# A change to a kernel

A Trainium2 kernel in raw Bass. Each change is traced through the code before it is run; then its result is given, and at the end why.

## The inputs

From the reference program:

~~~python
kernel_name = 'mk_flamingo_gated_d1_seqx_r2_c4f081'
~~~

The reference program's inputs, by name, type and shape:

~~~text
x: float32 [8, 100, 1024]
ctx_512: float32 [8, 722, 256]
g_xattn: float32 [1]
g_ffn: float32 [1]
L0_xattn_Wq: float32 [1024, 1024]
L0_xattn_Wkv_expand: float32 [2048, 256]
L0_xattn_Wout: float32 [1024, 1024]
L0_ffn_w1: float32 [4096, 1024]
L0_ffn_w2: float32 [1024, 4096]
~~~

## The kernel

This version passes the check below. Parts that the changes do not touch are left out, as marked.

~~~python
from contextlib import ExitStack
import concourse.bass as bass
from concourse import mybir
F32 = mybir.dt.float32
BF16 = mybir.dt.bfloat16
F8 = mybir.dt.float8e4
F16 = mybir.dt.float16
I16 = mybir.dt.int16
I32 = mybir.dt.int32
ALU = mybir.AluOpType
ACT = mybir.ActivationFunctionType
AX = mybir.AxisListType
P = 128
B, S, H = 8, 100, 1024
L = 256
HD = 64
F = 4096
N = B * S
HALF = N // 2
HB = B // 2
KC = H // P
# ... lines 22 to 25 left out
Q_MAX = 127.0
BIG = 3.0e38
TINY = 1e-30
EXPONENT = 0x7F800000
TOP = 2.0 ** 14
# ... lines 31 to 37 stand in the diff
REST = N - (TT - 1) * P
NG = P // REST
NPAIR = 4
HW = FC * P // NPAIR
LAST_PAIR = NPAIR * (TT - 1)
WORK = 4 * H
CUT = 3 * P
SIDE = [slice(0, CUT), slice(CUT, N)]
WIDE = N - CUT
def flamingo_layer(nc, x_tok, x_t, ctx_t, wq, wkv, wv, wout, w1, w2, g_attn, g_ffn, out_t):
    with ExitStack() as ctx:
        def sb(name, shape, dt):
            return ctx.enter_context(nc.sbuf_tensor(name, shape, dt))
        def sem(name):
            return ctx.enter_context(nc.semaphore(name))
        def sems(names):
            return [sem(name) for name in names.split()]
        region_x = sb("region_x", [P, KC * N], F32)
        xn_T = region_x[:].bitcast(F16).rearrange("p (s c t) -> p s c t", s=2, c=KC)
        x2_T = region_x[:].rearrange("p (c t) -> p c t", c=KC)
        region_aw = sb("region_aw", [P, max(KC * N + KC * H, 2 * F + FC * WIDE // 2)], F32)
        attn_T = region_aw[:, 0:KC * N].bitcast(F16).rearrange("p (s c t) -> p s c t", s=2, c=KC)
        wout_p = region_aw[:, KC * N:KC * N + KC * H].bitcast(F16).rearrange("p (s o f) -> p s o f", s=2, o=KC)
        wv_all = region_aw[:, 0:LC * H]
        h_rows = region_aw[:, 0:2 * F].rearrange("p (r i m) -> p r i m", r=2, i=NPAIR)
        hq_b = region_aw[:, 2 * F:2 * F + FC * WIDE // 2].bitcast(BF16).rearrange("p (j t) -> p j t", j=FC)
        region_w1 = sb("region_w1", [P, B * H], F32)
        x_rows = region_w1[0:S, :].rearrange("p (b f) -> p b f", b=B)
        w1_q = region_w1[:].bitcast(F8).rearrange("p (j k m) -> p j k m", j=FC, k=KC)
        region_w2 = sb("region_w2", [P, B * H], F32)
# ... lines 68 to 72 left out
        region_h = sb("region_h", [P, FC * CUT // 2], F32)
        q_T = region_h[:, 0:2 * N].rearrange("p (r t) -> p r t", r=2)
        k_T = region_h[:, 2 * N:4 * N].rearrange("p (r t) -> p r t", r=2)
        v_rows = region_h[0:S, 4 * N:4 * N + 2 * B * P].rearrange("p (r b f) -> p r b f", r=2, b=B)
# ... lines 77 to 82 left out
        NSM = 4
        region_q = sb("region_q", [P, KC * N // 2], F32)
        sm = region_q[0:S, 0:NSM * HALF].rearrange("p (r b k) -> p r b k", r=NSM, b=HB)
        pT = region_q[0:S, NSM * HALF:(NSM + 2) * HALF].rearrange("p (r t) -> p r t", r=2)
# ... lines 87 to 90 left out
        region_c = sb("region_c", [P, LC * N], F32)
        ctx_sb = region_c[:].rearrange("p (c t) -> p c t", c=LC)
        stage = sb("stage", [P, NSTAGE, H], F32)
        region_i = sb("region_i", [P, NWI * H], I16)
        wint = region_i[:].rearrange("p (r m) -> p r m", r=NWI)
        hint = wint[:, 2:4]
        region_d = sb("region_d", [P, 2 * P + H // 2], F32)
        diag = region_d[:, 0:2 * P].rearrange("p (r m) -> p r m", r=2)
        hb = [region_c[:, c * H // 2:(c + 1) * H // 2].bitcast(BF16) for c in range(3)]\
            + [region_d[:, 2 * P:].bitcast(BF16)]
        peaks = region_d[:, 0:2 * P].rearrange("p (r m) -> p r m", r=2)
# ... lines 102 to 121 stand in the diff
        gates = sb("gates", [P, 2], F32)
        gt = sb("gt", [P, 2], F32)
        wsum = sb("wsum", [P, 2, NTILE], F32)
        wtot = sb("wtot", [P, 2, 4], F32)
        wm = sb("wm", [P, NJOB + 2], F32)
        wg = sb("wg", [P, NJOB + 2], F32)
        ws = sb("ws", [P, NJOB + 1], F32)
        wi = sb("wi", [P, NJOB + 1], F32)
        pair = [ctx.enter_context(nc.psum_tensor(f"pair{i}", [P, 1024], F32)) for i in range(2)]
        bank = [p[:, i * 512:(i + 1) * 512] for p in pair for i in range(2)]
        bank += [ctx.enter_context(nc.psum_tensor(f"bank{i}", [P, 512], F32))[:, 0:512] for i in range(4, 8)]
        x_in = [sem(f"x_in{b}") for b in range(B)]
# ... lines 134 to 139 left out
        stage_in = [sem(f"stage_in{r}") for r in range(NSTAGE)]
        consts_made, dve_own, pool_own, act_own, gate_done = sems("consts_made dve_own pool_own act_own gate_done")
        ln1_act, ln1_var, ln1_sd, ln1_ready, x_normed = sems("ln1_act ln1_var ln1_sd ln1_ready x_normed")
        x_normed_pool, tr1_done, xn_hi, xn_lo = sems("x_normed_pool tr1_done xn_hi xn_lo")
        wv_in, v_ws, peaks_made, peak_found, ws_done = sems("wv_in v_ws peaks_made peak_found ws_done")
        w_hi, w_lo = sems("w_hi w_lo")
        proj_done, qk_out, v_out, scores_done, min_done = sems("proj_done qk_out v_out scores_done min_done")
        exp_done, rcp_done, normed, p_turned, pT_out, pv_done = sems("exp_done rcp_done normed p_turned pT_out pv_done")
        attn_out, attn_lo = sems("attn_out attn_lo")
        abs_done, mag_done, sums_done, tot_done, scale_done, w_int = sems("abs_done mag_done sums_done tot_done scale_done w_int")
        w_quant, w_sign = sems("w_quant w_sign")
        o_done, x2_out, x2_turned, mean_done, xc_done = sems("o_done x2_out x2_turned mean_done xc_done")
        ln2_var, ln2_root, k_done, xi_done, xb_done = sems("ln2_var ln2_root k_done xi_done xb_done")
# ... lines 153 to 159 stand in the diff
        MAX_V = (NJOB, "M", 0)
        job_slot = {4 * (c - 2): c for c in range(2, KC)} | {9 + 2 * o: KC + o for o in range(KC)}
        slot_units = {-2: [(0, "K", 0), (0, "K", 1), (0, "M", 0), (0, "V", 0), (0, "V", 1)],
                      -1: [(0, "Q", 0), (1, "M", 0), (0, "Q", 1)]}
        for c in range(1, KC):
# ... lines 165 to 169 left out
        slot_units[MEAN_SLOT].append(SUM_W1)
# ... lines 171 to 187 left out
        NUMBER = {u: n for n, u in enumerate(unit_order)}
        reader = {"K": qk_out, "Q": qk_out, "V": v_out, "S": scale_done, "M": peak_found}
# ... lines 190 to 193 left out
        def projected(e, unit):
            e.wait_ge(proj_done, NUMBER[unit] + 1)
        ORDER = [0, 1] + [job_slot[t] for t in sorted(job_slot)]
        AT = {job: n for n, job in enumerate(ORDER)}
        def job_data(job):
# ... lines 199 to 201 left out
            return wout_raw[:, o % 3], wout_p[:, :, o], wout_in[o % 3], 16 * (o // 3 + 1)
        NT = 4 * NTILE
        FIRST_ROUND = MEAN_SLOT + 1
        FFN_SLOT = 47
        def slot_of(n):
            p, k = divmod(n, NTILE)
# ... lines 208 to 214 stand in the diff
            p, k = divmod(n, NTILE)
            return LOADS[p] + k - (NSTAGE if p % 2 else 0)
        def tile_of(k):
            return (k - NSTAGE) % NTILE
        tiles_of = {}
        for n in range(NT):
            tiles_of.setdefault(slot_of(n), []).append(n)
        LAST_SLOT = slot_of(NT - 1)
        def tiles_rounded(s):
            return [n // (2 * NTILE) * NTILE + n % NTILE for n in tiles_of.get(s, []) if n // NTILE % 2]
        def stage_tile(n):
            return stage[:, load_of(n) % NSTAGE, :]
        def stage_wait(e, n):
            e.wait_ge(stage_in[load_of(n) % NSTAGE], 16 * (load_of(n) // NSTAGE + 1))
        def abs_by_dve(t):
            return t % 2 == 1 and slot_of(t // NTILE * NTILE + t) < NGROUP
        def measured(e, t):
            e.wait_ge(mag_done if abs_by_dve(t) else abs_done, sum(abs_by_dve(v) == abs_by_dve(t) for v in range(t + 1)))
        def stage_free(e, n):
            load = load_of(n) - NSTAGE
            if load < 0:
                return
            w, i = divmod(load, 2 * NTILE - NSTAGE)
            if i < NTILE - NSTAGE:
                measured(e, w * NTILE + i)
            else:
                e.wait_ge(w_int, w * NTILE + i - (NTILE - NSTAGE) + 1)
        def by_dve(t):
            return t % 2 == 0
        def quantised(e, t):
            e.wait_ge(w_quant if by_dve(t) else w_sign, sum(by_dve(v) == by_dve(t) for v in range(t + 1)))
        def quantised_to(e, last):
            quantised(e, last)
            quantised(e, max(t for t in range(last) if by_dve(t) != by_dve(last)))
# ... lines 249 to 255 stand in the diff
            return w1_q[:, i] if w == 0 else w2_q[:, i // 4, i % 4 * KC:(i % 4 + 1) * KC]
        AT_OUTPUT_PE = {8: [("x2", 0)], 9: [("x2", 1)], 10: [("x2", 2)], 12: [("xq", 0)], 13: [("xq", 1)],
                        14: [("xq", 2)]}
        AT_OUTPUT_DVE = {8: [("stats", 0)], 9: [("stats", 1), ("absmax", 0)],
                         10: [("scales", 0), ("stats", 2), ("absmax", 1)],
# ... lines 261 to 264 left out
        TURN_X2 = {4 * n - 11: n for n in range(3, TT)}
        TURN_XQ = {4 * n - 6: n for n in range(3, TT)}
        SPREAD_E = {LAST_PAIR - 3 + t: t for t in range(4)}
        SPREAD_E_LATE = {0: TT - 3, 1: TT - 2, 4: TT - 1}
        USE = {("xq", n): n for n in range(TT)}
        TURN_H = {FFN_SLOT + 4 * t + 8: t for t in range(TT)}
        def hq_parts(t):
            if t == TT - 1:
                return [(slice(g * REST, (g + 1) * REST), g, slice(WIDE - REST, WIDE)) for g in range(NG)]
            a = t * P - SIDE[t // 3].start
            return [(slice(0, P), 0, slice(a, a + P))]
        def h_moved(e, t, c):
            e.wait_ge(hq_in[c], 16 * sum(len(hq_parts(v)) for v in range(t + 1) if c < chunks(v)))
        def turn_bank(*use):
            return bank[6 + USE[use] % 2].bitcast(BF16)
        def turn_read(e, *use):
            e.wait_ge(turn_out, USE[use] + 1)
        def was_turned(e, *use):
            e.wait_ge(turned, USE[use] + 1)
        def tokens(n):
            return min(P, N - n * P)
        def ln2_rows(n):
# ... lines 287 to 300 stand in the diff
            def load_wq(c):
                if c >= 2:
                    sp.wait_ge(w_lo, AT[c - 2] + 1)
                sp.dma_start(wq_raw[:, c % 2], wq[c]).then_inc(wq_in[c % 2], 16)
# ... lines 305 to 312 left out
            def load_tile(n):
                p, k = divmod(n, NTILE)
                if p % 2 and k < NSTAGE:
                    return
                stage_free(sp, n)
                sp.dma_start(stage_tile(n), (w1, w2)[p // 2][tile_of(k) if p % 2 else k])\
                    .then_inc(stage_in[load_of(n) % NSTAGE], 16)
            def turn_h(t):
                was_turned(sp, "xq", 2 if t < 3 else TT - 1)
                for c in range(chunks(t)):
                    hb_made(sp, t, c)
                    for rows, g, where in hq_parts(t):
                        blocks = slice((c + g) * KC, (c + g + 1) * KC)
                        sp.dma_start_transpose(hq[t > 2][:, blocks, where], hb[c][rows, :]).then_inc(hq_in[c], 16)
# ... lines 327 to 331 left out
            for b in range(4, B):
# ... lines 333 to 338 left out
            for n in range(NSTAGE):
# ... lines 340 to 342 left out
            for s in range(LAST_SLOT + 1):
# ... lines 344 to 354 left out
                for n in tiles_of.get(s, []):
                    if n >= NSTAGE:
# ... lines 357 to 359 left out
            for t in range(4):
                if FFN_SLOT + 4 * t + 8 > LAST_SLOT:
                    turn_h(t)
            sp.wait_ge(d_done, TT)
            for g in range(1, NG):
                sp.dma_start(row[g * REST:(g + 1) * REST, 6, TT - 1:TT], row[0:REST, 6, TT - 1:TT]).then_inc(d6_in, 16)
            for t in range(4, TT):
# ... lines 367 to 372 left out
                        .then_inc(y_out[u % NY], 16)
            for r in range(NY):
                sp.wait_ge(y_out[r], 16 * 2 * KC // NY)
        @block.gpsimd
# ... lines 377 to 390 stand in the diff
                t = p // 2 * NTILE + i
# ... lines 392 to 403 stand in the diff
                pool.wait_ge(ln2_var, n + 1)
                w = tokens(n)
                nc.gpsimd.tensor_tensor(row[0:w, 2, n:n + 1], row[0:w, 0, n:n + 1], minus_half[0:w, 0:1], ALU.pow)\
                    .then_inc(ln2_root, 1)
            def round_h(t):
                pool.wait_ge(s_done, t + 1)
                for c in range(chunks(t)):
                    if t == 0 and c == 0:
                        all_quantised(pool, 0)
# ... lines 413 to 426 stand in the diff
                    nc.gpsimd.tensor_scalar(x_rows[:, b, :], x_rows[:, b, :], tiny[:, 2, b:b + 1], tiny[:, 6, b:b + 1],
                                            ALU.mult, ALU.add).then_inc(x_normed_pool, 1)
            ln1_norm(0)
            ln1_norm(1)
            for s in range(LAST_SLOT + 1):
                if 1 <= s <= NGROUP:
                    g = s - 1
                    pool.wait_ge(rcp_done, g + 1)
                    nc.gpsimd.tensor_tensor(sm[:, g % NSM], sm[:, g % NSM],
                                            srcp[:, g % 2, :].to_broadcast([S, HB, S]), ALU.mult).then_inc(normed, 1)
                if s == FFN_SLOT - 4:
                    for n in range(3):
                        inverse_root(n)
                i = s - FFN_SLOT
                if i > 0 and i % NPAIR == NPAIR - 1:
                    round_h(i // NPAIR)
                if i - 1 in TURN_X2:
                    inverse_root(TURN_X2[i - 1])
                for n in tiles_of.get(s, []):
                    if n // NTILE % 2 == 1:
                        round_tile(n)
            round_h(TT - 1)
        @block.scalar
        def _(act):
            def root(dst, src):
                return nc.scalar.activation(dst, src, ACT.Sqrt)
# ... lines 453 to 463 left out
            def ln1_root(half):
                act.wait_ge(ln1_var, half + 1)
                root(tiny[:, 1, half * HB:(half + 1) * HB], tiny[:, 0, half * HB:(half + 1) * HB]).then_inc(ln1_sd, 1)
            def copy_xn(m):
                half, c = divmod(m, KC)
                act.wait_ge(tr1_done, m + 1)
                nc.scalar.copy(xn_T[:, 0, c, half * HALF:(half + 1) * HALF], bank[3 + m % 5][:, 0:HALF])\
# ... lines 471 to 477 left out
            def copy_unit(c, kind, half):
# ... lines 479 to 481 left out
                src = bank[NUMBER[c, kind, half] % 3][:, 0:HALF]
                t = slice(half * HALF, (half + 1) * HALF)
                if kind == "K":
                    nc.scalar.copy(k_T[:, c % 2, t], src).then_inc(qk_out, 1)
                else:
                    nc.scalar.activation(q_T[:, c % 2, t], src, ACT.Copy, scale=wi[:, c:c + 1]).then_inc(qk_out, 1)
            def sign_tile(t):
                act.wait_ge(w_int, t + 1)
                nc.scalar.activation(quantised_tile(t), wint[:, int_slot(t), :].rearrange("p (k m) -> p k m", k=KC),
                                     ACT.Sign, saturate=False).then_inc(w_sign, 1)
            def abs_tile(n):
                p, i = divmod(n, NTILE)
                stage_wait(act, n)
                if n == 2 * NTILE:
                    all_quantised(act, 0)
                t = p // 2 * NTILE + i
# ... lines 498 to 502 left out
            root(tiny[:, 3, 0:1], ones[0:S, 0:1])
# ... lines 504 to 523 left out
            for s in range(NGROUP + 3):
                if s < NGROUP:
# ... lines 526 to 530 left out
                    for b in range(HB):
                        last = nc.scalar.activation(sm[:, s % NSM, b, :], bank[3 + s % 2][0:S, b * S:(b + 1) * S],
                                                    ACT.Exp, bias=least[:, s % 2, b:b + 1], scale=-1.0,
                                                    accum_out=ssum[:, s % 2, b:b + 1])
                    last.then_inc(exp_done, 1)
                for t in tiles_rounded(s - 1):
                    if not by_dve(t):
                        sign_tile(t)
# ... lines 539 to 541 left out
                if 2 <= s < NGROUP + 2:
# ... lines 543 to 546 left out
                    nc.scalar.copy(pT[:, g % 2, :], bank[5 + g % 2][0:S, 0:HALF]).then_inc(pT_out, 1)
                if 4 <= s < NGROUP + 3 and s % 2 == 0:
# ... lines 549 to 552 left out
                    nc.scalar.activation(attn_T[:, 0, q // 2, (q % 2) * HALF:(q % 2 + 1) * HALF], bank[7][:, 0:HALF],
# ... lines 554 to 556 left out
                for n in tiles_of.get(s, []):
                    if n // NTILE % 2 == 0 and not abs_by_dve(n // (2 * NTILE) * NTILE + n % NTILE):
                        abs_tile(n)
            def centre(n):
                act.wait_ge(mean_done, n + 1)
                if n == 0:
                    act.wait_ge(pv_done, NGROUP)
# ... lines 564 to 569 left out
                for i in range(2):
                    ins = nc.scalar.activation(xc[0:w, i * 512:(i + 1) * 512], bank[4 + i][0:w, :], ACT.Identity,
                                               bias=row[0:w, 7, n:n + 1])
                ins.then_inc(xc_done, 1)
# ... lines 574 to 580 left out
            def copy_xq(n):
                was_turned(act, "xq", n)
                w = tokens(n)
                src = turn_bank("xq", n).rearrange("p (c t) -> p c t", c=KC)[:, :, 0:w]
                nc.scalar.copy(xq_T[:, :, n * P:n * P + w], src).then_inc(turn_out, 1)
            def gelu(i):
                t, c = divmod(i, NPAIR)
                act.wait_ge(f1_done, i + 1)
                act.wait_ge(d_done, t + 1)
                if i == 0:
                    act.wait_ge(o_done, 2 * KC)
                if t >= 2:
                    act.wait_ge(h_int, NPAIR * (t - 1))
                if t == TT - 1:
# ... lines 595 to 600 stand in the diff
                    act.wait_ge(f1_done, LAST_PAIR + 1)
                a, b = ((0, 4 * P), (4 * P, N))[r]
                nc.scalar.copy(e_bc[:, a:b], bank[4 + r][:, 0:b - a]).then_inc(e_out, 1)
            ln2 = {"centre": centre, "round": round_x, "xq": copy_xq}
            for s in range(NGROUP + 3, FFN_SLOT - 3):
# ... lines 606 to 609 left out
            for i in range(LAST_PAIR + 1):
                gelu(i)
                if i in TURN_XQ:
                    copy_xq(TURN_XQ[i])
                if i - 1 in TURN_X2:
                    centre(TURN_X2[i - 1])
                if i - 3 in TURN_X2:
                    round_x(TURN_X2[i - 3])
# ... lines 618 to 623 stand in the diff
        def _(dve):
            count = [0]
            def link(ins):
                count[0] += 1
                ins.then_inc(dve_own, 1)
# ... lines 629 to 641 left out
            def find_peak(unit, first, count):
                projected(dve, unit)
                src = bank[NUMBER[unit] % 3][:, 0:count * P].rearrange("p (r m) -> p r m", r=count)
                nc.vector.tensor_reduce(wg[:, first:first + count], src, AX.X, ALU.max).then_inc(peak_found, 1)
# ... lines 646 to 649 left out
            def scale(job):
# ... lines 651 to 654 left out
                if job < KC:
                    nc.vector.tensor_scalar(wi[:, job:job + 1], g, -HD ** -0.5 / (TOP * XN_SCALE), None, ALU.mult)
                else:
                    if job == KC:
                        dve.wait_ge(gate_done, 1)
                    link(nc.vector.tensor_scalar(wi[:, job:job + 1], g, 1.0 / TOP, wi[:, NJOB:NJOB + 1],
                                                 ALU.mult, ALU.mult))
                    nc.vector.tensor_tensor(wi[:, job:job + 1], wi[:, job:job + 1], gt[:, 0:1], ALU.mult)
# ... lines 663 to 668 left out
            def v_magnitudes():
# ... lines 670 to 674 left out
                for r in range(2):
                    last = nc.vector.tensor_scalar(peaks[:, r, :], ident[:], wm[:, NJOB + r:NJOB + r + 1], None,
                                                   ALU.mult)
                last.then_inc(peaks_made, 1)
            def attn_scale():
# ... lines 680 to 684 left out
                nc.vector.tensor_scalar(wi[:, NJOB:NJOB + 1], g, 1.0 / TOP, None, ALU.mult)
                nc.vector.tensor_scalar(ws[:, NJOB:NJOB + 1], ws[:, NJOB:NJOB + 1], TOP, None, ALU.mult)\
                    .then_inc(v_ws, 1)
            def ln1_stats(b):
                dve.wait_ge(x_in[b], 16)
                for t in range(2):
                    last = nc.vector.bn_stats(bn[:, b, t, :], x_rows[:, b, t * 512:(t + 1) * 512])
                link(last)
                link(nc.vector.bn_aggr(mv[:, b, :], bn[:, b, :, :]))
            def ln1_norm(half):
                hs = slice(half * HB, (half + 1) * HB)
                even, odd = (slice(half * HB + i, (half + 1) * HB, 2) for i in range(2))
                nc.vector.tensor_scalar(tiny[:, 7, even], mv[:, even, 0], -1.0, None, ALU.mult)
                nc.vector.tensor_scalar(tiny[:, 0, even], mv[:, even, 1], LN_EPS, None, ALU.add)
                dve.wait_ge(ln1_act, HB // 2 * (half + 1))
# ... lines 700 to 706 left out
                for b in range(half * HB, (half + 1) * HB, 2):
                    nc.vector.tensor_scalar(x_rows[:, b, :], x_rows[:, b, :], tiny[:, 7, b:b + 1], tiny[:, 2, b:b + 1],
                                            ALU.add, ALU.mult).then_inc(x_normed, 1)
            def xn_low(m):
                half, c = divmod(m, KC)
                t = slice(half * HALF, (half + 1) * HALF)
                dve.wait_ge(xn_hi, m + 1)
                nc.vector.tensor_tensor(xn_T[:, 1, c, t], bank[3 + m % 5][:, 0:HALF], xn_T[:, 0, c, t], ALU.subtract)\
                    .then_inc(xn_lo, 1)
            def copy_v(c, half):
                u = NUMBER[c, "V", half]
# ... lines 718 to 720 left out
                nc.vector.tensor_copy(v_rows[:, c % 2, half * HB:(half + 1) * HB, :],
                                      bank[u % 3][0:S, :].rearrange("p (b f) -> p b f", b=HB)).then_inc(v_out, 1)
            def clip_tile(t):
                dve.wait_ge(w_int, t + 1)
                nc.vector.tensor_scalar(quantised_tile(t), wint[:, int_slot(t), :].rearrange("p (k m) -> p k m", k=KC),
                                        1.0, -1.0, ALU.min, ALU.max, saturate=False).then_inc(w_quant, 1)
            def sum_tile(n):
                p, i = divmod(n, NTILE)
# ... lines 729 to 731 left out
            def sum_columns(w):
                tiles = range(NTILE * w, NTILE * (w + 1))
                measured(dve, max(t for t in tiles if abs_by_dve(t)))
                measured(dve, max(t for t in tiles if not abs_by_dve(t)))
                nc.vector.tensor_reduce(wtot[:, w, 0:1], wsum[:, w, :], AX.X, ALU.add).then_inc(sums_done, 1)
            def finish_scale(w):
                if w == 0:
# ... lines 739 to 745 stand in the diff
                nc.vector.tensor_scalar(wtot[:, w, 3:4], wtot[:, w, 1:2], 1.0 / Q_MAX, None, ALU.mult)\
                    .then_inc(scale_done, 1)
            ln1_stats(0)
            ln1_stats(2)
            dve.wait_ge(consts_made, 4)
# ... lines 751 to 768 left out
            def attn_low(q):
                dve.wait_ge(attn_out, q + 1)
                c, t = q // 2, slice(q % 2 * HALF, (q % 2 + 1) * HALF)
                nc.vector.scalar_tensor_tensor(attn_T[:, 1, c, t], bank[7][:, 0:HALF], ws[:, NJOB:NJOB + 1],
                                               attn_T[:, 0, c, t], ALU.mult, ALU.subtract).then_inc(attn_lo, 1)
            def invert_sums(g):
                dve.wait_ge(exp_done, g + 1)
# ... lines 776 to 778 left out
            for s in range(NGROUP):
# ... lines 780 to 782 left out
                nc.vector.tensor_reduce(least[:, s % 2, :],
                                        bank[3 + s % 2][0:S, 0:HALF].rearrange("p (b k) -> p b k", b=HB),
                                        AX.X, ALU.min).then_inc(min_done, 1)
                for t in tiles_rounded(s - 1):
                    if by_dve(t):
                        clip_tile(t)
                if s >= 5 and s % 2 == 1:
                    attn_low((s - 5) // 2)
                if s == MEAN_SLOT + 1:
                    finish_scale(0)
# ... lines 793 to 805 left out
                for n in tiles_of.get(s, []):
                    if n // NTILE % 2 == 0 and abs_by_dve(n // (2 * NTILE) * NTILE + n % NTILE):
# ... lines 808 to 810 left out
            invert_sums(NGROUP - 1)
            def gated_add(u):
                half, o = divmod(u, KC)
                dve.wait_ge(o_done, u + 1)
# ... lines 815 to 821 stand in the diff
                dve.wait_ge(x2_turned, n + 1)
                w = tokens(n)
                for i in range(2):
                    last = nc.vector.bn_stats(bn2[0:w, n % 2, i, :], bank[4 + i][0:w, :])
                link(last)
                link(nc.vector.bn_aggr(mv2[0:w, n, :], bn2[0:w, n % 2, :, :]))
                nc.vector.tensor_scalar(row[0:w, 7, n:n + 1], mv2[0:w, n, 0:1], -1.0, None, ALU.mult)\
                    .then_inc(mean_done, 1)
                nc.vector.tensor_scalar(row[0:w, 0, n:n + 1], mv2[0:w, n, 1:2], LN_EPS, None, ALU.add)\
                    .then_inc(ln2_var, 1)
            def ln2_absmax(n):
                dve.wait_ge(xc_done, n + 1)
# ... lines 834 to 856 left out
            attn_low(2 * KC - 2)
            for u in range(2 * KC):
                if u == 3:
                    attn_low(2 * KC - 1)
# ... lines 861 to 866 stand in the diff
                last = nc.vector.tensor_reduce(h_part[:, t % 2, c:c + 1], h_rows[:, t % 2, c, :], AX.X, ALU.max,
                                               apply_absolute_value=True)
                link(last)
            def h_scales(t, am):
# ... lines 871 to 879 left out
            def spread_parts():
                t = TT - 1
                nc.vector.tensor_scalar(in_group[:], groups[:], h_part[:, t % 2, 0:1], None, ALU.mult)\
                    .then_inc(parts_made, 1)
            def rest_scales():
                t = TT - 1
                dve.wait_ge(parts_in, 1)
                am = row[:, 4, t:t + 1]
                link(nc.vector.tensor_reduce(am, bank[1][:, 0:NG], AX.X, ALU.max))
                h_scales(t, am)
            def cast_h(t, c):
                dve.wait_ge(h_int, NPAIR * t + c + 1)
                if t:
                    h_moved(dve, t - 1, c)
                nc.vector.tensor_copy(hb[c], hint[:, c % 2]).then_inc(hb_dve, 1)
            def diag_e(t):
                if t >= 2:
                    dve.wait_ge(e_done, t - 1)
                w = tokens(t)
                nc.vector.tensor_scalar(diag[0:w, t % 2, 0:w], ident[0:w, 0:w], row[0:w, 9, t:t + 1], None, ALU.mult)\
                    .then_inc(e_diag, 1)
            link(nc.vector.tensor_reduce(same[:, 0, :], ident[:].rearrange("p (g t) -> p t g", g=NG), AX.X, ALU.add))
            nc.vector.tensor_reduce(groups[:], ident[:].rearrange("p (g t) -> p g t", g=NG), AX.X, ALU.add)
            nc.vector.tensor_copy(same[:, 1:NG, :], same[:, 0:1, :].to_broadcast([P, NG - 1, REST]))\
                .then_inc(same_made, 1)
# ... lines 905 to 912 stand in the diff
                    spread_parts()
                if t and c < 2:
                    cast_h(t - 1, 2 * c)
                if i in TURN_X2:
# ... lines 917 to 921 left out
                if i - 3 in TURN_X2:
                    cast_x(TURN_X2[i - 3])
                if i + 1 in SPREAD_E:
                    diag_e(SPREAD_E[i + 1])
                for v in turned_to_sign(i):
# ... lines 927 to 932 stand in the diff
                half, o = divmod(u, KC)
                dve.wait_ge(f2_done, u + 1)
                dve.wait_ge(e_out, half + 1)
                if u >= NY:
# ... lines 937 to 939 left out
                nc.vector.tensor_tensor(y, bank[(2 + u) % 4][:, 0:w], e_bc[:, SIDE[half]], ALU.mult)\
# ... lines 941 to 943 left out
                if u == 0:
                    rest_scales()
                    diag_e(TT - 1)
                if u == 1:
                    cast_h(TT - 1, 0)
        @block.tensor
        def _(pe):
            def turn_x(half):
                pe.wait_ge(consts_made, 4)
                pe.wait_ge(x_normed, HB // 2 * (half + 1))
                pe.wait_ge(x_normed_pool, HB // 2 * (half + 1))
                for c in range(KC):
# ... lines 956 to 958 left out
                    for b in range(HB):
                        last = nc.tensor.transpose(bank[3 + m % 5][:, b * S:(b + 1) * S],
                                                   x_rows[:, half * HB + b, c * P:(c + 1) * P], ident[0:S, 0:S])
                    last.then_inc(tr1_done, 1)
            def split_product(out, w, x, ks, first, final):
                for k in ks:
                    wk = [w[:, p, k * P:(k + 1) * P] for p in range(2)]
                    xk = [x[:, p, k] for p in range(2)]
                    for n, (a, b) in enumerate(((0, 0), (0, 1), (1, 0))):
                        last = nc.tensor.matmul(out, wk[a], xk[b], start=(k == first and n == 0),
                                                stop=(k == final and n == 2))
                return last
            def project(c, kind, half, ks=range(KC)):
                u = NUMBER[c, kind, half]
# ... lines 973 to 975 left out
                t = slice(half * HALF, (half + 1) * HALF)
# ... lines 977 to 980 left out
                if kind == "S":
                    last = total(0)
                elif kind == "M":
                    pe.wait_ge(peaks_made, COPIED[c, kind, half])
                    count = 2 if c == NJOB else 1
                    last = nc.tensor.matmul(bank[u % 3][:, 0:count * P], ones[:], region_d[:, 0:count * P],
                                            start=True, stop=True)
                elif kind == "K":
                    for k in range(LC):
                        last = nc.tensor.matmul(bank[u % 3][:, 0:HALF], w[:, k, :], ctx_sb[:, k, t],
                                                start=(k == 0), stop=(k == LC - 1))
                elif kind == "V":
                    for b in range(HB):
                        n = half * HB + b
                        for k in range(LC):
                            last = nc.tensor.matmul(bank[u % 3][0:S, b * P:(b + 1) * P],
                                                    ctx_sb[:, k, n * S:(n + 1) * S], w[:, LC + k, :],
                                                    start=(k == 0), stop=(k == LC - 1))
                else:
# ... lines 1000 to 1002 left out
                    last = split_product(bank[u % 3][:, 0:HALF], wq_p[:, c % 2], xn_T[:, :, :, t], ks, 0, KC - 1)
                if KC - 1 in ks:
                    last.then_inc(proj_done, 1)
            def scores(q):
                c, half = divmod(q, 2)
                unit_copied(pe, (c, "Q", half))
                unit_copied(pe, (c, "K", half))
                if q == 0:
                    pe.wait_ge(xn_lo, 2 * KC)
                else:
# ... lines 1013 to 1019 stand in the diff
                        rows = slice(HD * h, HD * (h + 1))
                        last = nc.tensor.matmul(bank[3 + h][0:S, b * S:(b + 1) * S], q_T[rows, c % 2, t],
                                                k_T[rows, c % 2, t], start=False, stop=(b == HB - 1))
                        if b == HB - 1:
                            last.then_inc(scores_done, 1)
            def turn_p(g):
# ... lines 1026 to 1028 left out
                for b in range(HB):
                    last = nc.tensor.transpose(bank[5 + g % 2][0:S, b * S:(b + 1) * S], sm[:, g % NSM, b, :],
                                               ident[0:S, 0:S])
                last.then_inc(p_turned, 1)
            def weigh_v(q):
                c, half = divmod(q, 2)
# ... lines 1035 to 1038 left out
                for b in range(HB):
                    for h in range(2):
                        last = nc.tensor.matmul(bank[7][HD * h:HD * (h + 1), b * S:(b + 1) * S],
                                                v_rows[:, c % 2, half * HB + b, HD * h:HD * (h + 1)],
                                                pT[:, h, b * S:(b + 1) * S], start=True, stop=True)
# ... lines 1044 to 1050 stand in the diff
                if 0 in ks:
                    pe.wait_ge(w_lo, NJOB)
                    if u < 3:
                        pe.wait_ge(v_out, 2 * KC)
# ... lines 1055 to 1062 stand in the diff
            def turn_x2(n):
                pe.wait_ge(x2_out, KC * (1 if n < 3 else 2))
                if n == 0:
# ... lines 1066 to 1071 stand in the diff
                for c in range(KC):
                    last = nc.tensor.transpose(bank[4 + c // 4][0:w, c % 4 * P:(c % 4 + 1) * P],
                                               x2_T[:, c, n * P:n * P + w], ident[:])
                last.then_inc(x2_turned, 1)
            def turn_free(*use):
                n = USE[use]
                if n == 0:
                    pe.wait_ge(pT_out, NGROUP)
                elif n == 1:
# ... lines 1081 to 1083 left out
            def turn_xq(n):
# ... lines 1085 to 1088 left out
                for c in range(KC):
                    last = nc.tensor.transpose(out[:, c * P:c * P + w], ln2_rows(n)[2][0:w, c * P:(c + 1) * P],
                                               ident_b[0:w, 0:w])
                last.then_inc(turned, 1)
            def hidden(i):
# ... lines 1094 to 1102 stand in the diff
                    turn_read(pe, "xq", t)
                w = tokens(t)
                for n in range(2):
                    out = bank[2 * (i % 2) + n]
                    for kk in range(KC):
                        x = xq_T[:, kk, t * P:t * P + w]
                        for g in range(NG if w < P else 1):
                            j = KC * g + 4 * n if w < P else 4 * (2 * c + n)
                            last = nc.tensor.matmul(out[g * REST:g * REST + w, :], x, w1_q[:, j:j + 4, kk, :],
                                                    start=(kk == 0), stop=(kk == KC - 1))
                last.then_inc(f1_done, 1)
            def spread_e(t):
                pe.wait_ge(e_diag, t + 1)
                if t == 0:
                    pe.wait_ge(xc_done, TT)
                    pe.wait_ge(mean_done, TT)
                w = tokens(t)
                nc.tensor.matmul(bank[4 + t // 4][:, t % 4 * P:t % 4 * P + w], ones[0:w, :], diag[0:w, t % 2, 0:w],
                                 start=True, stop=True).then_inc(e_done, 1)
            def gather_parts():
# ... lines 1123 to 1129 stand in the diff
                if u < 2:
                    pe.wait_ge(h_done, LAST_PAIR)
                elif u == 2:
                    pe.wait_ge(h_done, LAST_PAIR + 1)
                elif u == 3:
                    pe.wait_ge(s_done, TT)
                else:
                    pe.wait_ge(y_scaled, u - 3)
                if u < KC:
                    quantised_to(pe, NTILE + (4 * (o + 2) - 1 if o < KC - 1 else NTILE - 1))
                for c in range(NPAIR):
                    h_moved(pe, 2 if half == 0 else TT - 1, c)
                for kk in range(FC):
                    last = nc.tensor.matmul(bank[(2 + u) % 4][:, 0:(CUT, WIDE)[half]], w2_q[:, o, kk, :], hq[half][:, kk, :],
                                            start=(kk == 0), stop=(kk == FC - 1))
                last.then_inc(f2_done, 1)
# ... lines 1146 to 1155 left out
            for s in range(NGROUP + 3):
                if s < NGROUP and s % 2 == 0:
# ... lines 1158 to 1165 left out
                if 2 <= s < NGROUP + 2:
                    turn_p(s - 2)
                if s == NGROUP + 2:
# ... lines 1169 to 1171 left out
                if s == NGROUP + 1:
                    for u in range(3):
                        out_proj(u, range(KC - 1, KC))
                    out_proj(3)
            ln2 = {"x2": turn_x2, "xq": turn_xq}
            for u in range(5, 2 * KC):
# ... lines 1178 to 1188 stand in the diff
                    turn_xq(TURN_XQ[i])
                if i in SPREAD_E:
                    spread_e(SPREAD_E[i])
            for u in range(2 * KC):
                output(u)
# ... lines 1194 to 1197 left out
def kernel(x, ctx_512, g_xattn, g_ffn, L0_xattn_Wq, L0_xattn_Wkv_expand, L0_xattn_Wout, L0_ffn_w1, L0_ffn_w2):
# ... lines 1199 to 1208 left out
    arrays = {
        "x_tok": x,
        "x_t": x.reshape(N, KC, P).transpose(2, 1, 0),
        "ctx_t": ctxs[:, :S].reshape(N, LC, P).transpose(2, 1, 0),
# ... lines 1213 to 1230 left out
    return np.ascontiguousarray(got.reshape(H, N).T).reshape(B, S, H)
~~~

## The check

Each version is built for the chip and then run in the instruction-level simulator with its race detector on. The run must end, and the outputs must be finite and agree with the reference within bounds. A version can fail by a data race, a semaphore race, a deadlock, NaN or inf, wrong values, a read of memory that it has not written, or a refusal by the build. The simulator fills memory that was never written with NaN and refuses most reads of bytes that still belong to an earlier tile. The race detector takes semaphore waits and drains, with what follows from them, as order. Queue order serves between TensorE's matmuls and transposes, except in the row-tile case below; on another engine it does not order a compute instruction's write after an earlier compute instruction's read, whatever the distance. It also counts as data races, when nothing orders them, two engines on one PSUM bank and 32-partition quadrant, reads included; two matmuls from different row tiles of one tiling mode into one bank and quadrant; and two Pool instructions in which different Q7 cores both read or both write the same 16 partitions, the cores being counted from each operand's start partition. A wait on an engine's compute instruction covers its earlier compute instructions. Most reads of SBUF or PSUM bytes last written under another tensor's name are refused, padding included.

## Change 1, to the kernel above

~~~diff
--- before.py
+++ after.py
@@ -31,7 +31,7 @@
 XN_SCALE = 2.0 ** 10
 NSTAGE = 4
 NTILE = FC
-NWI = 4
+NWI = 5
 NJOB = 2 * KC
 NGROUP = 4 * KC
 TT = -(-N // P)
@@ -102,20 +102,20 @@
         ident = sb("ident", [P, P], F32)
         ident_b = sb("ident_b", [P, P], BF16)
         ones = sb("ones", [P, P], F32)
-        mask = sb("mask", [S, HB, S], BF16)
-        bn = sb("bn", [S, B, 2, 6], F32)
-        mv = sb("mv", [S, B, 2], F32)
+        region_m = sb("region_m", [P, HB * S // 2], F32)
+        mask = region_m[0:S, :].bitcast(BF16).rearrange("p (b k) -> p b k", b=HB)
+        bn2 = sb("bn2", [P, B, 2, 6], F32)
+        mv2 = sb("mv2", [P, B, 2], F32)
+        bn, mv = bn2[0:S], mv2[0:S]
         sums = sb("sums", [S, 2, B], F32)
         scratch = region_aw[0:S, LC * H:LC * H + H]
         tiny = sb("tiny", [S, 8, B], F32)
         minus_half = sb("minus_half", [P, HB], F32)
         row = sb("row", [P, 10, TT], F32)
-        bn2 = sb("bn2", [P, 2, 2, 6], F32)
-        mv2 = sb("mv2", [P, TT, 2], F32)
         h_part = sb("h_part", [P, 2, NPAIR], F32)
         groups = sb("groups", [P, NG], F32)
         in_group = sb("in_group", [P, NG], F32)
-        same = sb("same", [P, NG, REST], F32)
+        same = region_m[:, 0:NG * REST].rearrange("p (g t) -> p g t", g=NG)
         least = sb("least", [S, 2, HB], F32)
         ssum = sb("ssum", [S, 2, HB], F32)
         srcp = sb("srcp", [S, 2, HB], F32)
@@ -153,7 +153,7 @@
         turned, turn_out, d_done, d6_in, same_made = sems("turned turn_out d_done d6_in same_made")
         hq_in = [sem(f"hq_in{c}") for c in range(NPAIR)]
         f1_done, h_done, parts_made, parts_in, s_done = sems("f1_done h_done parts_made parts_in s_done")
-        h_int, hb_dve, hb_pool, e_diag, e_done, e_out = sems("h_int hb_dve hb_pool e_diag e_done e_out")
+        h_int, hb_dve, hb_act, e_diag, e_done, e_out = sems("h_int hb_dve hb_act e_diag e_done e_out")
         f2_done, y_scaled, y_added = sems("f2_done y_scaled y_added")
         MEAN_SLOT = 14
         SUM_W1 = (0, "S", 0)
@@ -208,7 +208,7 @@
             if p == 2:
                 return 28 + k // 2 if k < 4 else 26 + k if k < 8 else 34 + (k - 8) * 10 // 24
             if p == 3:
-                return FFN_SLOT - 2 + k // 2 if k < NSTAGE else FFN_SLOT + 2 + (k - NSTAGE) * 22 // 28
+                return FFN_SLOT - 2 + k // 2 if k < NSTAGE else FFN_SLOT + (k - NSTAGE) * 24 // 28
             return (2 * k // 5, FIRST_ROUND + 2 * k // 5)[p]
         LOADS = (0, NTILE, 2 * NTILE - NSTAGE, 3 * NTILE - NSTAGE)
         def load_of(n):
@@ -249,7 +249,7 @@
         def all_quantised(e, w):
             quantised_to(e, NTILE * (w + 1) - 1)
         def int_slot(t):
-            return t % NWI if t < NTILE else t % 2
+            return t % 4 if t < NTILE else (0, 1, 4)[t % 3]
         def quantised_tile(t):
             w, k = divmod(t, NTILE)
             i = tile_of(k)
@@ -287,14 +287,16 @@
             a = 0 if n < 3 else 1
             return xc_rows[a][:, n % 2], xi_rows[a][:, n % 2], xb_rows[a][:, n % 2]
         def turned_to_sign(i):
-            late = tiles_rounded(LAST_SLOT) if i == LAST_PAIR else []
-            return tiles_rounded(FFN_SLOT + i - (3 if i < 3 else 2)) + late if i else []
+            return tiles_rounded(FFN_SLOT + i - 3) if i else []
+        LATE = [t for s in range(FFN_SLOT + LAST_PAIR - 2, LAST_SLOT + 1) for t in tiles_rounded(s)]
+        def out_bank(u):
+            return bank[u % 3 if u < 2 * KC - 1 else 3]
         def chunks(t):
             return NPAIR if t < TT - 1 else 1
-        def by_pool(c):
+        def by_act(c):
             return c % 2 == 1
         def hb_made(e, t, c):
-            e.wait_ge(hb_pool if by_pool(c) else hb_dve, 2 * t + c // 2 + 1)
+            e.wait_ge(hb_act if by_act(c) else hb_dve, 2 * t + c // 2 + 1)
         block = ctx.enter_context(nc.Block())
         @block.sync
         def _(sp):
@@ -377,14 +379,14 @@
         def _(pool):
             pool.memset(ident[:], 0.0).then_inc(pool_own, 1)
             pool.memset(ident_b[:], 0.0).then_inc(pool_own, 1)
-            pool.memset(mask[:], 0.0).then_inc(pool_own, 1)
+            pool.memset(mask, 0.0).then_inc(pool_own, 1)
             pool.memset(minus_half[:], -0.5).then_inc(pool_own, 1)
             pool.memset(ones[:], 1.0).then_inc(consts_made, 1)
             pool.wait_ge(pool_own, 4)
             for m in (ident, ident_b):
                 pool.affine_select(out=m[:], in_=m[:], compare_op=ALU.not_equal, fill=1.0, base=0,
                                    pattern=[[-1, P]], channel_multiplier=1).then_inc(consts_made, 1)
-            pool.affine_select(out=mask[:], in_=mask[:], compare_op=ALU.is_ge, fill=BIG, base=0,
+            pool.affine_select(out=mask, in_=mask, compare_op=ALU.is_ge, fill=BIG, base=0,
                                pattern=[[0, HB], [-1, S]], channel_multiplier=1).then_inc(consts_made, 1)
             def round_tile(n):
                 p, i = divmod(n, NTILE)
@@ -392,12 +394,12 @@
                 stage_wait(pool, n)
                 if i == 0:
                     pool.wait_ge(scale_done, p // 2 + 1)
-                if t in (NTILE, NTILE + 1):
+                if t == NTILE:
                     all_quantised(pool, 0)
-                elif t >= NTILE:
-                    quantised(pool, t - 2)
-                elif t >= NWI:
-                    quantised(pool, t - NWI)
+                elif t >= NTILE + 3:
+                    quantised(pool, t - 3)
+                elif 4 <= t < NTILE:
+                    quantised(pool, t - 4)
                 nc.gpsimd.tensor_scalar(wint[:, int_slot(t), :], stage_tile(n), wtot[:, p // 2, 2:3], 0.0,
                                         ALU.mult, ALU.add).then_inc(w_int, 1)
             def inverse_root(n):
@@ -413,14 +415,9 @@
                     if c % 2 == 0 and 2 * t + c // 2:
                         pool.wait_ge(hb_dve, 2 * t + c // 2)
                     if c % 2 == 1 and 2 * t + c // 2:
-                        pool.wait_ge(hb_pool, 2 * t + c // 2)
+                        pool.wait_ge(hb_act, 2 * t + c // 2)
                     nc.gpsimd.tensor_scalar(hint[:, c % 2], h_rows[:, t % 2, c, :], row[:, 8, t:t + 1], 0.0,
                                             ALU.mult, ALU.add).then_inc(h_int, 1)
-                    if by_pool(c):
-                        pool.wait_ge(h_int, 4 * t + c + 1)
-                        if t:
-                            h_moved(pool, t - 1, c)
-                        nc.gpsimd.tensor_copy(hb[c], hint[:, c % 2]).then_inc(hb_pool, 1)
             def ln1_norm(half):
                 pool.wait_ge(ln1_ready, half + 1)
                 for b in range(half * HB + 1, (half + 1) * HB, 2):
@@ -595,6 +592,11 @@
                     act.wait_ge(d6_in, 16 * (NG - 1))
                 nc.scalar.activation(h_rows[:, t % 2, c, :], pair[i % 2][:, :], ACT.Gelu, scale=row[:, 6, t:t + 1])\
                     .then_inc(h_done, 1)
+            def cast_h(t, c):
+                act.wait_ge(h_int, NPAIR * t + c + 1)
+                if t:
+                    h_moved(act, t - 1, c)
+                nc.scalar.copy(hb[c], hint[:, c % 2]).then_inc(hb_act, 1)
             def copy_e(r):
                 act.wait_ge(e_done, (4, TT)[r])
                 if r == 0:
@@ -618,6 +620,13 @@
                 for t in turned_to_sign(i):
                     if not by_dve(t):
                         sign_tile(t)
+                t, c = divmod(i, NPAIR)
+                if t and c < 2:
+                    cast_h(t - 1, 2 * c + 1)
+            cast_h(TT - 2, 3)
+            for t in LATE:
+                if not by_dve(t):
+                    sign_tile(t)
             copy_e(0)
             copy_e(1)
         @block.vector
@@ -739,7 +748,7 @@
                     projected(dve, SUM_W1)
                 else:
                     dve.wait_ge(tot_done, 1)
-                src = bank[NUMBER[SUM_W1] % 3 if w == 0 else 3]
+                src = bank[NUMBER[SUM_W1] % 3 if w == 0 else 5]
                 link(nc.vector.tensor_scalar(wtot[:, w, 1:2], src[:, 0:1], 1.0 / (F * H), Q_EPS,
                                              ALU.mult, ALU.max))
                 link(nc.vector.reciprocal(wtot[:, w, 2:3], wtot[:, w, 1:2]))
@@ -815,7 +824,7 @@
                 if u < KC and u % 2 == 0:
                     dve.wait_ge(xT_in[u // 2], 16)
                 x2 = x2_T[:, o, half * HALF:(half + 1) * HALF]
-                nc.vector.scalar_tensor_tensor(x2, bank[u % 3][:, 0:HALF], wi[:, KC + o:KC + o + 1], x2,
+                nc.vector.scalar_tensor_tensor(x2, out_bank(u)[:, 0:HALF], wi[:, KC + o:KC + o + 1], x2,
                                                ALU.mult, ALU.add)\
                     .then_inc(x2_out, 1)
             def ln2_stats(n):
@@ -861,6 +870,8 @@
                 gated_add(u)
                 for step, n in AT_OUTPUT_DVE.get(u, []):
                     ln2[step](n)
+                if u == 14:
+                    finish_scale(1)
             def largest_h(i):
                 t, c = divmod(i, NPAIR)
                 dve.wait_ge(h_done, i + 1)
@@ -905,8 +916,6 @@
             for i in range(LAST_PAIR + 1):
                 t, c = divmod(i, NPAIR)
                 largest_h(i)
-                if i == 0:
-                    finish_scale(1)
                 if c == NPAIR - 1:
                     tile_scales(t)
                 if i == LAST_PAIR:
@@ -927,6 +936,9 @@
                     if by_dve(v):
                         clip_tile(v)
             cast_h(TT - 2, 2)
+            for v in LATE:
+                if by_dve(v):
+                    clip_tile(v)
             diag_e(TT - 3)
             diag_e(TT - 2)
             for u in range(2 * KC):
@@ -1013,7 +1025,7 @@
                     pe.wait_ge(exp_done, 2 * q)
                 for h in range(2):
                     nc.tensor.matmul(bank[3 + h][0:S, 0:HALF], ident_b[0:S, 0:S],
-                                     mask[:].rearrange("p b k -> p (b k)"), start=True, stop=False)
+                                     mask.rearrange("p b k -> p (b k)"), start=True, stop=False)
                 for b in range(HB):
                     t = slice((half * HB + b) * S, (half * HB + b + 1) * S)
                     for h in range(2):
@@ -1044,7 +1056,7 @@
                 last.then_inc(pv_done, 2)
             def total(w):
                 pe.wait_ge(sums_done, w + 1)
-                out = bank[NUMBER[SUM_W1] % 3 if w == 0 else 3]
+                out = bank[NUMBER[SUM_W1] % 3 if w == 0 else 5]
                 return nc.tensor.matmul(out[:, 0:1], ones[:], wtot[:, w, 0:1], start=True, stop=True)
             def out_proj(u, ks=range(KC)):
                 half, o = divmod(u, KC)
@@ -1055,8 +1067,10 @@
                         pe.wait_ge(qk_out, 4 * KC)
                     else:
                         pe.wait_ge(x2_out, u - 2)
+                        if u == 2 * KC - 1:
+                            pe.wait_ge(exp_done, NGROUP)
                 pe.wait_ge(attn_lo, 2 * ks[-1] + 1 + half)
-                last = split_product(bank[u % 3][:, 0:HALF], wout_p[:, :, o],
+                last = split_product(out_bank(u)[:, 0:HALF], wout_p[:, :, o],
                                      attn_T[:, :, :, half * HALF:(half + 1) * HALF], ks, 0, KC - 1)
                 if KC - 1 in ks:
                     last.then_inc(o_done, 1)
@@ -1066,6 +1080,8 @@
                     pe.wait_ge(exp_done, NGROUP)
                     pe.wait_ge(pT_out, NGROUP)
                 else:
+                    if n == 3:
+                        pe.wait_ge(scale_done, 2)
                     pe.wait_ge(xc_done, n)
                     pe.wait_ge(mean_done, n)
                 w = tokens(n)
@@ -1094,9 +1110,9 @@
                 t, c = divmod(i, NPAIR)
                 if i == 0:
                     all_quantised(pe, 0)
+                    pe.wait_ge(x2_out, 2 * KC - 2)
+                elif i == 1:
                     pe.wait_ge(x2_out, 2 * KC)
-                elif i == 1:
-                    pe.wait_ge(scale_done, 2)
                 else:
                     pe.wait_ge(h_done, i - 1)
                 if c == 0:
@@ -1123,7 +1139,7 @@
                 pe.wait_ge(same_made, 1)
                 pe.wait_ge(parts_made, 1)
                 pe.wait_ge(h_done, LAST_PAIR + 1)
-                nc.tensor.matmul(bank[1][:, 0:NG], same[:].rearrange("p g t -> p (g t)"), in_group[:],
+                nc.tensor.matmul(bank[1][:, 0:NG], same.rearrange("p g t -> p (g t)"), in_group[:],
                                  start=True, stop=True).then_inc(parts_in, 1)
             def output(u):
                 half, o = divmod(u, KC)
@@ -1178,11 +1194,12 @@
                 out_proj(u)
                 for step, n in AT_OUTPUT_PE.get(u, []):
                     ln2[step](n)
+                if u == 14:
+                    pe.wait_ge(xc_done, 3)
+                    pe.wait_ge(mean_done, 3)
+                    total(1).then_inc(tot_done, 1)
             for i in range(LAST_PAIR + 1):
                 hidden(i)
-                if i == 0:
-                    pe.wait_ge(exp_done, NGROUP)
-                    total(1).then_inc(tot_done, 1)
                 if i in TURN_X2:
                     turn_x2(TURN_X2[i])
                 if i in TURN_XQ:
~~~

### Trace

1. Hunks in order.
- NWI 4→5: region_i grows to 5 slots.
- mask and same become views of region_m; bn and mv become views of bn2 and mv2.
- hb_pool becomes hb_act.
- slot_of for p=3 becomes `FFN_SLOT + (k - NSTAGE) * 24 // 28`.
- int_slot becomes t % 4, then (0,1,4)[t % 3].
- turned_to_sign changes; LATE, out_bank and by_act are new.
- The Pool waits in round_tile change. The odd casts move from Pool to ScalarE.
- The column total for w=1 moves from bank 3 to bank 5 and to u == 14.
- out_proj(15) moves to bank 3. hidden(0) and hidden(1) get new waits; turn_x2(3) waits on scale_done.

2. Space. region_i grows by 2048 bytes per partition. Merging same saves 512. bn, mv, bn2, mv2 took 384+64+96+56 and now take 448, saving 152. Net growth is 1384.
The printed tensors sum as: region_x 25600, region_aw 59392, w1 and w2 65536, region_h 24576, region_q 12800, region_c 6400, stage 16384, region_i 10240, region_d 3072. That is 224000, and the small tensors add about 3900, giving about 227900 against 229376. The old sum of about 226500 already exceeds 208 KiB, so this build cannot be reserving the whole default scratch. At most about 1.4 KiB remains, less any scratch and whatever a left-out line allocates.

3. region_m. mask needs 4·100 bf16 = 200 words, and same needs 4·32 = 128. Does the write of same meet mask reads? PE reads mask in scores. DVE writes same after gated_add(15), which waits `o_done` 16, an increment later in PE order than every scores call. All 128 partitions of same are written before gather_parts waits same_made. The tensor name is the same, so no stale-name read arises.

4. bn2/mv2. ln2_stats rewrites bytes that ln1_stats and ln1_norm used. DVE is not ordered by its queue for this, but many `link` waits on dve_own fall between. The views keep `[:, b, t, :]` indexing legal. Closed.

5. Integer slots. t=32 takes slot 4, 33 slot 0, 34 slot 1, 35 slot 4. Tile 32 waits all_quantised(0), which frees slots 0 and 1 for 33 and 34. From 35 on, `quantised(pool, t - 3)` names exactly the previous owner. Below 32, t-4 is the owner. From tile 32 on, slots 2 and 3 are hint only, and round_h(0) waits all_quantised first.

6. Coverage of tiles. p=3 slots: k=0..3 at 45,45,46,46; k=4,5 at 47; k=6 at 48; k=30 at 69; k=31 at 70. turned_to_sign(1..24) covers slots 45..68 and LATE covers 69 and 70. Every tile is signed once and in order, so the parity counts hold.

7. Can Pool and the signers block each other early? Pool at slot 47 rounds k=5 and waits quantised(34), slot 46, which DVE clips at i=2. DVE at i=2 must not need Pool beyond slot 47. `inverse_root(TURN_X2[i - 1])` for n=3 comes at Pool slot 49. If DVE calls the n=3 scales at i=2 before the clip, that is a cycle. Lines 917 to 921 are left out: five lines between the tests `i in TURN_X2` and `i - 3 in TURN_X2`. Stats, then tests for i-1 and i-2, would fill them, but this is not shown. The printed lines of centre(3) at ACT i=2 wait only for mean_done. No printed line makes the cycle.

8. Middle trip. Pool at slot s needs a tile of slot s-2 or s-3, signed at i ≤ s-46. At s=50 round_h(0) comes first, and DVE's cast_h(0,0) at i=4 needs only that. round_h(t), c=3, waits hb_act for cast_h(t,1) at ACT i=4t+4, behind signs of slot 48+4t, which Pool has already rounded. gelu(4t+4) needs h_int 4t, already given. cast_h waits for turn_h(t-1), at SP slot 51+4t; loads there wait for tiles four back, slot about 47+4t. No cycle.

9. Last trip. round_h(5) falls at slot 70. Its c=3 waits hb_act 11 = cast_h(5,1), ACT i=24, after slot-68 signs. Pool then rounds k=31, waiting k=28 in slot 67. DVE does cast_h(5,2) then LATE; ACT does cast_h(5,3) then LATE. copy_e follows. SP's `2 * t + c // 2 + 1` matches the ACT order 1, 3 per t.

10. The cast itself. ACT reads int16 hint and writes bf16 in SBUF, legal. It waits h_int for the data and `h_moved(act, t - 1, c)` for hb. Pool's rewrite of hint waits hb_act 2t + c//2, the previous odd cast. hb[1] lies over ctx_sb, whose PE reads precede f1_done. Closed.

11. Banks. out_proj(15) writes bank 3; `pe.wait_ge(exp_done, NGROUP)` covers ScalarE's reads there, and exp in turn follows the DVE minima. hidden(0) writes banks 0 and 1; x2_out 14 covers u=12 (bank 0) and u=13 (bank 1). hidden(1) writes 2 and 3 after x2_out 16, covering u=14 and 15. gelu(0) touches only banks 0 and 1 while DVE may read 2 or 3. h_rows over attn_T is guarded by o_done 16.

12. Bank 5. total(1) waits xc_done 3 and mean_done 3, so tile 2's centre and bn_stats reads are over. DVE reads it in finish_scale(1), and turn_x2(3) waits `scale_done` 2 before rewriting. Turned xq data uses banks 6 and 7.

13. Does DVE at u=14 hang on tot_done? PE issues total(1) after out_proj(14) and turn_xq(2). out_proj(14) needs x2_out 12. turn_xq(2) already had to finish before out_proj(15), so its DVE work cannot sit at u=15. total(1) also waits sums_done 2. The call of sum_columns(1) is left out (lines 261 to 264 or 834 to 856); at DVE u=15 or later it would deadlock. ACT's last abs is in slot 43, inside range(35, 44), with no printed need of u=15.

14. Weighing. No printed line gives a fault. The riskiest new access is out_proj(15) and hidden(0) on reassigned banks, closed by `pe.wait_ge(exp_done, NGROUP)` and `x2_out, 2 * KC - 2`. The residual risk is a deadlock through the unseen sum_columns(1) or the unseen scales call, then space. The forecast is a pass.

Verdict before the run: it passes the check (chance of passing: 77 in 100).

### Result

The version passed the check. It also gave the right result on a Trainium2 chip.

## Why change 1 passed

A near version deadlocked:

~~~text
DeadlockException: Deadlock detected!
simulate(): machine quiescent with 14 timeline(s) still parked — deadlock:
  Core 0: ACT waits for PL, PL waits for ACT.
  Core 0: ACT is stuck at I-1718 (Activation, kernel.py:487): w_int (Sem168) is 63 and must be >= 64. PL I-792 (TensorScalarPtr, kernel.py:403) would add 1, but comes 2 instructions after I-789, where PL is stuck.
  Core 0: PL is stuck at I-789 (TensorScalarPtr, kernel.py:419): hb_act (Sem197) is 10 and must be >= 11. ACT I-1721 (TensorCopy, kernel.py:599) would add 1, but comes 2 instructions after I-1718, where ACT is stuck;
~~~

From that version to this one:

~~~diff
--- before.py
+++ after.py
@@ -287,9 +287,9 @@
             a = 0 if n < 3 else 1
             return xc_rows[a][:, n % 2], xi_rows[a][:, n % 2], xb_rows[a][:, n % 2]
+        def turned_to_sign(i):
+            return tiles_rounded(FFN_SLOT + i - 3) if i else []
+        LATE = [t for s in range(FFN_SLOT + LAST_PAIR - 2, LAST_SLOT + 1) for t in tiles_rounded(s)]
         def out_bank(u):
             return bank[u % 3 if u < 2 * KC - 1 else 3]
-        def turned_to_sign(i):
-            late = [t for s in range(FFN_SLOT + LAST_PAIR - 2, LAST_SLOT + 1) for t in tiles_rounded(s)]
-            return (tiles_rounded(FFN_SLOT + i - 3) if i else []) + (late if i == LAST_PAIR else [])
         def chunks(t):
             return NPAIR if t < TT - 1 else 1
@@ -625,4 +625,7 @@
                     cast_h(t - 1, 2 * c + 1)
             cast_h(TT - 2, 3)
+            for t in LATE:
+                if not by_dve(t):
+                    sign_tile(t)
             copy_e(0)
             copy_e(1)
@@ -934,4 +937,7 @@
                         clip_tile(v)
             cast_h(TT - 2, 2)
+            for v in LATE:
+                if by_dve(v):
+                    clip_tile(v)
             diag_e(TT - 3)
             diag_e(TT - 2)
~~~

The tight place is the last pass. Tile 63 (k = 31) has slot `FFN_SLOT + (k - NSTAGE) * 24 // 28` = 47 + 23 = 70. In that slot Pool first runs `round_h(i // NPAIR)`, which is round_h(5). Its c = 3 step waits `pool.wait_ge(hb_act, 2 * t + c // 2)` for 11, and only then does Pool round tile 63. The eleventh hb_act increment is cast_h(5, 1), which ScalarE issues at i = 24.

The near version put the late tiles into `turned_to_sign(LAST_PAIR)`, so at i = 24 ScalarE signed tile 63 before that cast. Its message shows this. ACT I-1718 waits for w_int 64, which PL I-792 would add. PL I-789 waits for hb_act 11, which ACT I-1721, the cast at i = 24, would add. Each stands in front of the instruction that the other needs.

Here `turned_to_sign(24)` reaches slot 68 only, and ScalarE's loop over `LATE` (slots 69 and 70) follows `cast_h(TT - 2, 3)`. The cast is no longer behind the sign of tile 63, so Pool gets its 11 and goes on to tile 63. The rule is in-order issue with blocking waits. It follows from the code and the message.

The trace in hindsight. The forecast was right. Step 9 decided it: round_h(5) in slot 70 waits hb_act 11, cast_h(5, 1) follows only the slot-68 signs, and `LATE` comes after the casts. Step 14 then ranked the bank moves as the riskiest access, although the near version broke on the ordering of step 9. Steps 7 and 13 rested on left-out lines, the scales call for n = 3 and the place of sum_columns(1); the simulator run ended, so neither deadlocks there. Step 2 left the space total open to unseen allocations, and the build accepted it. The chip's right result is separate evidence from the simulator's pass.

To carry over. When work moves to another engine's queue, and that engine also waits on the queue it left, check the last trip: each cast that the producer waits for must be issued before any wait for what the producer makes afterwards.
